# A change to a kernel

A Trainium2 kernel in Tile. Each change is traced through the code before it is run; then its result is given, and at the end why.

## The inputs

From the reference program:

~~~python
kernel_name = 'mk_adaln_d2_jaxref_r8_508d01'
~~~

The reference program's inputs, by name, type and shape:

~~~text
L0_attn_x: float32 [32, 256, 128]
L0_attn_Wq: float32 [128, 128]
L0_attn_bq: float32 [128]
L0_attn_Wk: float32 [128, 128]
L0_attn_bk: float32 [128]
L0_attn_Wv: float32 [128, 128]
L0_attn_bv: float32 [128]
L0_attn_Wo: float32 [128, 128]
L0_attn_bo: float32 [128]
L0_attn_slopes: float32 [16]
L0_ffn_router_weight: float32 [128, 16]
L0_ffn_gate_up_proj: float32 [16, 128, 128]
L0_ffn_gate_up_proj_bias: float32 [16, 128]
L0_ffn_down_proj: float32 [16, 64, 128]
L0_ffn_down_proj_bias: float32 [16, 128]
L0_c: float32 [32, 128]
L0_wmod: float32 [128, 768]
L1_attn_W_query: float32 [16, 128, 8]
L1_attn_W_key: float32 [16, 128, 8]
L1_attn_W_val: float32 [16, 128, 8]
L1_attn_W_out: float32 [16, 8, 128]
L1_ffn_router_w: float32 [16, 128]
L1_ffn_Wg: float32 [16, 128, 64]
L1_ffn_Wu: float32 [16, 128, 64]
L1_ffn_Wd: float32 [16, 64, 128]
L1_ffn_Sg: float32 [128, 256]
L1_ffn_Su: float32 [128, 256]
L1_ffn_Sd: float32 [256, 128]
L1_ffn_shared_gate_w: float32 [128, 1]
L1_c: float32 [32, 128]
L1_wmod: float32 [128, 768]
~~~

## The kernel

This version passes the check below.

~~~python
import math
from contextlib import ExitStack
import concourse.bass as bass
import concourse.tile as tile
from concourse import mybir
from concourse.masks import make_identity
from concourse._compat import with_exitstack
F32 = mybir.dt.float32
U32 = mybir.dt.uint32
AF = mybir.ActivationFunctionType
ALU = mybir.AluOpType
AX = mybir.AxisListType
PSUM = bass.MemoryType.PSUM
B, S, D = 32, 256, 128
H, HD = 16, 8
E, FI, FS = 16, 64, 256
EPS = 1e-5
P = 128
CB = 2
CT = CB * S
NT = CT // P
NCHUNK = B // CB
NQ = S // P
G, J, R = 4, 4, 32
R_ROW, R_COL = HD, HD + 1
NPAIR = E // 2
ALPHA, LIMIT = 1.702, 7.0
V_BQ, V_BK, V_SQ, V_SK, V_KONE, V_QONE, V_BO, V_BG, V_BU, V_SG = 0, 4, 8, 12, 16, 17, 18, 19, 27, 35
NVEC = 36
@with_exitstack
def two_layers(
    ctx: ExitStack,
    tc: tile.TileContext,
    x: bass.AP,
    cT0: bass.AP,
    cT1: bass.AP,
    wmod0: bass.AP,
    wmod1: bass.AP,
    vecs: bass.AP,
    bv: bass.AP,
    sel: bass.AP,
    wq0: bass.AP,
    wk0: bass.AP,
    wv0: bass.AP,
    wo0: bass.AP,
    wr0: bass.AP,
    wg0: bass.AP,
    wu0: bass.AP,
    wd0: bass.AP,
    bd0: bass.AP,
    wq1: bass.AP,
    wk1: bass.AP,
    wv1: bass.AP,
    wo1: bass.AP,
    wr1: bass.AP,
    wg1: bass.AP,
    wu1: bass.AP,
    wd1: bass.AP,
    sg1: bass.AP,
    su1: bass.AP,
    sd1: bass.AP,
    out: bass.AP,
):
    nc = tc.nc
    scale = 1.0 / math.sqrt(HD)
    const = ctx.enter_context(tc.tile_pool(name="const", bufs=1))
    def loaded(name, src, shape, eng=None):
        t = const.tile(shape, F32, tag=name, name=name)
        (eng or nc.sync).dma_start(t, src)
        return t
    xs = []
    def load_x(c):
        t = const.tile([P, NT, D], F32, tag=f"x{c}", name=f"x{c}")
        nc.sync.dma_start(t, x[c * CB : (c + 1) * CB].rearrange("b (t p) f -> p (b t) f", p=P))
        xs.append(t)
    load_x(0)
    vec = loaded("vec", vecs, [P, NVEC], nc.scalar)
    wq = [loaded("wq0", wq0, [P, G * P])]
    wk = [loaded("wk0", wk0, [P, G * P])]
    wv = [loaded("wv0", wv0, [P, D])]
    bvb = const.tile([P, D], F32, tag="bvb", name="bvb")
    nc.sync.dma_start(bvb, bv.partition_broadcast(P))
    wo = [loaded("wo0", wo0, [P, D])]
    wr = [loaded("wr0", wr0, [P, E])]
    for c in range(1, NCHUNK):
        load_x(c)
    sel_sb = loaded("sel", sel, [E, NPAIR * P])
    wg = [loaded("wg0", wg0, [P, E * FI])]
    wu = [loaded("wu0", wu0, [P, E * FI])]
    wd = [loaded("wd0", wd0, [P, NPAIR * D])]
    bd = loaded("bd0", bd0, [E, D])
    wq.append(loaded("wq1", wq1, [P, G * P]))
    wk.append(loaded("wk1", wk1, [P, G * P]))
    wv.append(loaded("wv1", wv1, [P, D]))
    wo.append(loaded("wo1", wo1, [P, D]))
    wr.append(loaded("wr1", wr1, [P, E]))
    wg.append(loaded("wg1", wg1, [P, E * FI]))
    wu.append(loaded("wu1", wu1, [P, E * FI]))
    wd.append(loaded("wd1", wd1, [P, NPAIR * D]))
    sg = loaded("sg1", sg1, [P, FS])
    su = loaded("su1", su1, [P, FS])
    sd = loaded("sd1", sd1, [P, 2, D])
    ident = const.tile([P, P], F32, tag="ident", name="ident")
    make_identity(nc, ident)
    mhalf = const.tile([P, NT], F32, tag="mhalf", name="mhalf")
    nc.gpsimd.memset(mhalf, -0.5)
    pos = const.tile([P, S], F32, tag="pos", name="pos")
    nc.gpsimd.iota(pos, [[1, S]], base=0, channel_multiplier=0, allow_small_or_imprecise_dtypes=True)
    iota_e = const.tile([P, NT, E], F32, tag="iota_e", name="iota_e")
    nc.gpsimd.iota(iota_e, [[0, NT], [1, E]], base=0, channel_multiplier=0, allow_small_or_imprecise_dtypes=True)
    vaug = []
    for i in range(2):
        t = const.tile([P, NQ, H, R], F32, tag=f"vaug{i}", name=f"vaug{i}")
        nc.gpsimd.memset(t, 0.0)
        nc.gpsimd.memset(t[:, :, :, HD : HD + 1], 1.0)
        vaug.append(t)
    mpad = []
    for g in range(G):
        t = const.tile([P, NQ, J, R], F32, tag=f"mpad{g}", name=f"mpad{g}")
        nc.gpsimd.memset(t, 0.0)
        mpad.append(t)
    nslope = const.tile([P, G], F32, tag="nslope", name="nslope")
    nc.vector.tensor_scalar(nslope, vec[:, V_SQ : V_SQ + G], -1.0, None, ALU.mult)
    bqs = const.tile([P, G], F32, tag="bqs", name="bqs")
    nc.vector.tensor_scalar(
        bqs, vec[:, V_BQ : V_BQ + G], scale, vec[:, V_QONE : V_QONE + 1], ALU.mult, ALU.add
    )
    bks = const.tile([P, G], F32, tag="bks", name="bks")
    nc.vector.tensor_scalar(
        bks, vec[:, V_BK : V_BK + G], vec[:, V_KONE : V_KONE + 1], None, ALU.add
    )
    qadd = const.tile([P, G, S], F32, tag="qadd", name="qadd")
    kadd = const.tile([P, G, S], F32, tag="kadd", name="kadd")
    for g in range(G):
        nc.vector.tensor_scalar(
            qadd[:, g, :], pos, nslope[:, g : g + 1], bqs[:, g : g + 1], ALU.mult, ALU.add
        )
        nc.vector.tensor_scalar(
            kadd[:, g, :], pos, vec[:, V_SK + g : V_SK + g + 1], bks[:, g : g + 1], ALU.mult, ALU.add
        )
    sgw = const.tile([P, P], F32, tag="sgw", name="sgw")
    nc.vector.tensor_copy(sgw, vec[:, V_SG : V_SG + 1].to_broadcast([P, P]))
    mods = []
    with tc.tile_pool(name="mod", bufs=2) as mp, tc.tile_pool(name="modp", bufs=2, space=PSUM) as mpp:
        for l in range(2):
            ct = mp.tile([P, B], F32, tag="ct", name=f"ct{l}")
            nc.scalar.dma_start(ct, (cT0, cT1)[l])
            wm = mp.tile([P, 6 * D], F32, tag="wm", name=f"wm{l}")
            nc.scalar.dma_start(wm, (wmod0, wmod1)[l])
            sig = mp.tile([P, B], F32, tag="sig", name=f"sig{l}")
            nc.scalar.activation(sig, ct, AF.Sigmoid)
            act = mp.tile([P, B], F32, tag="silu", name=f"silu{l}")
            nc.vector.tensor_tensor(act, ct, sig, ALU.mult)
            ps = mpp.tile([P, 6, B], F32, tag="ps", name=f"modps{l}")
            for k in range(6):
                nc.tensor.matmul(
                    ps[:, k, :], wm[:, k * D : (k + 1) * D], act, start=True, stop=True
                )
            m = const.tile([P, 6, B], F32, tag=f"mod{l}", name=f"mod{l}")
            nc.vector.tensor_copy(m, ps)
            for k in (1, 4):
                nc.vector.tensor_scalar(m[:, k, :], m[:, k, :], 1.0, None, ALU.add)
            for k in (2, 5):
                sgn = mp.tile([P, B], F32, tag="sgn", name=f"sgn{l}_{k}")
                nc.vector.tensor_scalar(sgn, m[:, k, :], 0.0, 2.0, ALU.is_ge, ALU.mult)
                neg = mp.tile([P, B], F32, tag="neg", name=f"neg{l}_{k}")
                nc.vector.tensor_scalar(neg, m[:, k, :], -1.0, 0.25, ALU.mult, ALU.max)
                mag = mp.tile([P, B], F32, tag="mag", name=f"mag{l}_{k}")
                nc.vector.tensor_tensor(mag, m[:, k, :], neg, ALU.max)
                nc.vector.scalar_tensor_tensor(m[:, k, :], sgn, -1.0, mag, ALU.add, ALU.mult)
            mods.append(m)
    gabo = const.tile([P, B], F32, tag="gabo", name="gabo")
    nc.vector.tensor_scalar(gabo, mods[0][:, 2, :], vec[:, V_BO : V_BO + 1], None, ALU.mult)
    h2s = [const.tile([P, CT], F32, tag=f"h2_{c}", name=f"h2_{c}") for c in range(NCHUNK)]
    scs = [const.tile([P, NT, E], F32, tag=f"sc_{c}", name=f"sc_{c}") for c in range(NCHUNK)]
    def per_seq(t, i):
        return t[:, i * S : (i + 1) * S]
    def norm_mod(c, l, k, hT, pools, u):
        work, small, mm = pools
        st = small.tile([P, NT, 6], F32, tag="st", name=f"st{u}")
        mv = small.tile([P, NT, 2], F32, tag="mv", name=f"mv{u}")
        for t in range(NT):
            nc.vector.bn_stats(st[:, t, :], xs[c][:, t, :])
            nc.vector.bn_aggr(mv[:, t, :], st[:, t, :])
        ve = small.tile([P, NT], F32, tag="ve", name=f"ve{u}")
        nc.vector.tensor_scalar(ve, mv[:, :, 1], EPS, None, ALU.add)
        rstd = small.tile([P, NT], F32, tag="rstd", name=f"rstd{u}")
        nc.gpsimd.tensor_tensor(rstd, ve, mhalf, ALU.pow)
        xn = work.tile([P, NT, D], F32, tag="xn", name=f"xn{u}")
        ps = mm.tile([P, CT], F32, tag="mm", name=f"xnT{u}")
        for t in range(NT):
            nc.vector.tensor_scalar(
                xn[:, t, :], xs[c][:, t, :], mv[:, t, 0:1], rstd[:, t : t + 1], ALU.subtract, ALU.mult
            )
            nc.tensor.transpose(ps[:, t * P : (t + 1) * P], xn[:, t, :], ident)
        for i in range(CB):
            b = c * CB + i
            nc.scalar.activation(
                per_seq(hT, i),
                per_seq(ps, i),
                AF.Identity,
                bias=mods[l][:, k, b : b + 1],
                scale=mods[l][:, k + 1, b : b + 1],
            )
    def residual(c, l, k, yT, bias, pools, u):
        work, _, mm = pools
        y2 = work.tile([P, CT], F32, tag="xn", name=f"y2{u}")
        for i in range(CB):
            b = c * CB + i
            nc.scalar.activation(
                per_seq(y2, i),
                per_seq(yT, i),
                AF.Identity,
                bias=0.0 if bias is None else bias[:, b : b + 1],
                scale=mods[l][:, k, b : b + 1],
            )
        back = mm.tile([P, NT, P], F32, tag="mm", name=f"back{u}")
        for t in range(NT):
            nc.tensor.transpose(back[:, t, :], y2[:, t * P : (t + 1) * P], ident)
        nc.vector.tensor_tensor(xs[c], back, xs[c], ALU.add)
    def router(c, l, pools, u):
        _, small, mm = pools
        lp = mm.tile([P, NT, E], F32, tag="mm", name=f"lp{u}")
        for t in range(NT):
            nc.tensor.matmul(
                lp[:, t, :], h2s[c][:, t * P : (t + 1) * P], wr[l], start=True, stop=True
            )
        val = small.tile([P, NT, E], F32, tag="val", name=f"val{u}")
        if l == 0:
            nc.vector.tensor_copy(val, lp)
        else:
            lg = small.tile([P, NT, E], F32, tag="lg", name=f"lg{u}")
            nc.vector.tensor_copy(lg, lp)
            mx = small.tile([P, NT, 1], F32, tag="mx", name=f"mx{u}")
            nc.vector.tensor_reduce(mx[:, :, 0], lg, AX.X, ALU.max)
            nc.vector.tensor_tensor(lg, lg, mx.to_broadcast([P, NT, E]), ALU.subtract)
            ex = small.tile([P, NT, E], F32, tag="ex", name=f"ex{u}")
            nc.scalar.activation(ex, lg, AF.Exp)
            sm = small.tile([P, NT, 1], F32, tag="sm", name=f"sm{u}")
            nc.vector.tensor_reduce(sm[:, :, 0], ex, AX.X, ALU.add)
            nc.vector.reciprocal(sm, sm)
            nc.vector.tensor_tensor(val, ex, sm.to_broadcast([P, NT, E]), ALU.mult)
        m8 = small.tile([P, NT, 8], F32, tag="m8", name=f"m8{u}")
        i8 = small.tile([P, NT, 8], U32, tag="i8", name=f"i8{u}")
        for t in range(NT):
            nc.vector.max(m8[:, t, :], val[:, t, :])
            nc.vector.max_index(i8[:, t, :], m8[:, t, :], val[:, t, :])
        ix = small.tile([P, NT, 2], F32, tag="ix", name=f"ix{u}")
        nc.vector.tensor_copy(ix, i8[:, :, 0:2])
        w = small.tile([P, NT, 2], F32, tag="w", name=f"w{u}")
        rs = small.tile([P, NT, 1], F32, tag="rs", name=f"rs{u}")
        if l == 0:
            d = small.tile([P, NT, 2], F32, tag="d", name=f"d{u}")
            nc.vector.tensor_tensor(
                d, m8[:, :, 0:2], m8[:, :, 0:1].to_broadcast([P, NT, 2]), ALU.subtract
            )
            top = small.tile([P, NT, 2], F32, tag="top", name=f"top{u}")
            nc.scalar.activation(top, d, AF.Exp)
        else:
            top = m8
        nc.vector.tensor_tensor(rs, top[:, :, 0:1], top[:, :, 1:2], ALU.add)
        nc.vector.reciprocal(rs, rs)
        nc.vector.tensor_tensor(w, top[:, :, 0:2], rs.to_broadcast([P, NT, 2]), ALU.mult)
        oh = [small.tile([P, NT, E], F32, tag=f"oh{n}", name=f"oh{n}{u}") for n in range(2)]
        for n in range(2):
            nc.vector.tensor_tensor(
                oh[n], iota_e, ix[:, :, n : n + 1].to_broadcast([P, NT, E]), ALU.is_equal
            )
            nc.gpsimd.tensor_tensor(
                oh[n], oh[n], w[:, :, n : n + 1].to_broadcast([P, NT, E]), ALU.mult
            )
        nc.gpsimd.tensor_tensor(scs[c], oh[0], oh[1], ALU.add)
    def attention_phase(l):
        with (
            tc.tile_pool(name=f"aw{l}", bufs=2) as work,
            tc.tile_pool(name=f"as{l}", bufs=2) as small,
            tc.tile_pool(name=f"ae{l}", bufs=3) as expp,
            tc.tile_pool(name=f"psc{l}", bufs=2, space=PSUM) as psc,
            tc.tile_pool(name=f"ppv{l}", bufs=2, space=PSUM) as ppv,
            tc.tile_pool(name=f"pmm{l}", bufs=2, space=PSUM) as mm,
        ):
            pools = (work, small, mm)
            def start(c):
                u = f"_a{l}_{c}"
                hT = work.tile([P, CT], F32, tag="hT", name=f"hT{u}")
                norm_mod(c, l, 0, hT, pools, u)
                qa = work.tile([P, G, CT], F32, tag="qa", name=f"qa{u}")
                ka = work.tile([P, G, CT], F32, tag="ka", name=f"ka{u}")
                for g in range(G):
                    for wt, to, add in ((wq, qa, qadd), (wk, ka, kadd)):
                        ps = mm.tile([P, CT], F32, tag="mm", name=f"qk{u}")
                        nc.tensor.matmul(
                            ps, wt[l][:, g * P : (g + 1) * P], hT, start=True, stop=True
                        )
                        mul = scale if to is qa else 1.0
                        if l == 0:
                            nc.vector.scalar_tensor_tensor(
                                to[:, g, :].rearrange("p (i s) -> p i s", i=CB),
                                ps.rearrange("p (i s) -> p i s", i=CB),
                                mul,
                                add[:, g : g + 1, :].to_broadcast([P, CB, S]),
                                ALU.mult,
                                ALU.add,
                            )
                        elif to is qa:
                            nc.scalar.mul(to[:, g, :], ps, mul)
                        else:
                            nc.scalar.activation(
                                to[:, g, :], ps, AF.Identity, bias=vec[:, V_KONE : V_KONE + 1]
                            )
                vp = mm.tile([P, NT, D], F32, tag="mm", name=f"vp{u}")
                for t in range(NT):
                    nc.tensor.matmul(
                        vp[:, t, :], hT[:, t * P : (t + 1) * P], wv[l], start=True, stop=True
                    )
                for i in range(CB):
                    for n in range(NQ):
                        to = vaug[i][:, n, :, 0:HD]
                        of = vp[:, i * NQ + n, :].rearrange("p (h d) -> p h d", h=H)
                        if l == 0:
                            nc.vector.tensor_tensor(
                                to, of, bvb.rearrange("p (h d) -> p h d", h=H), ALU.add
                            )
                        else:
                            nc.vector.tensor_copy(to, of)
                return qa, ka
            def maxima(qa, ka, i, g, half, u):
                sc = psc.tile([P, 2, NQ * S], F32, tag="sc", name=f"s1{u}_{g}_{half}")
                for n in range(NQ):
                    for jj in range(2):
                        r = slice((2 * half + jj) * R, (2 * half + jj + 1) * R)
                        q0 = i * S + n * P
                        nc.tensor.matmul(
                            sc[:, jj, n * S : (n + 1) * S],
                            qa[r, g, q0 : q0 + P],
                            ka[r, g, i * S : (i + 1) * S],
                            start=True,
                            stop=True,
                        )
                to = mpad[g][:, :, 2 * half : 2 * half + 2, R_ROW].rearrange("p n j -> p j n")
                nc.vector.tensor_reduce(
                    to, sc.rearrange("p j (n s) -> p j n s", n=NQ), AX.X, ALU.max, negate=True
                )
            def shifted(qa, i, g, u):
                ps = mm.tile([P, CT], F32, tag="mm", name=f"mT{u}_{g}")
                for n in range(NQ):
                    nc.tensor.transpose(
                        ps[:, n * P : (n + 1) * P], mpad[g][:, n].rearrange("p j r -> p (j r)"), ident
                    )
                q2 = work.tile([P, S], F32, tag="q2", name=f"q2{u}_{g}")
                nc.vector.tensor_tensor(q2, ps[:, :S], qa[:, g, i * S : (i + 1) * S], ALU.add)
                return q2
            def weigh(q2, ka, i, g, half, pv, u):
                sc = psc.tile([P, 2, NQ * S], F32, tag="sc", name=f"s2{u}_{g}_{half}")
                for n in range(NQ):
                    for jj in range(2):
                        r = slice((2 * half + jj) * R, (2 * half + jj + 1) * R)
                        k0 = i * S + n * P
                        nc.tensor.matmul(
                            sc[:, jj, n * S : (n + 1) * S],
                            ka[r, g, k0 : k0 + P],
                            q2[r, :],
                            start=True,
                            stop=True,
                        )
                ex = expp.tile([P, 2, NQ * S], F32, tag="ex", name=f"ex{u}_{g}_{half}")
                nc.scalar.activation(ex, sc, AF.Exp)
                for n in range(NQ):
                    for jj in range(2):
                        j = 2 * half + jj
                        nc.tensor.matmul(
                            pv[j * R : (j + 1) * R, g % 2, :],
                            vaug[i][:, n, g * J + j, :],
                            ex[:, jj, n * S : (n + 1) * S],
                            start=(n == 0),
                            stop=(n == NQ - 1),
                        )
            def attend(qa, ka, i, ctxT, u):
                cu = work.tile([P, G, S], F32, tag="cu", name=f"cu{u}")
                for half in range(2):
                    maxima(qa, ka, i, 0, half, u)
                pv = None
                for g in range(G):
                    q2 = shifted(qa, i, g, u)
                    if g % 2 == 0:
                        pv = ppv.tile([P, 2, S], F32, tag="pv", name=f"pv{u}_{g}")
                    for half in range(2):
                        if g + 1 < G:
                            maxima(qa, ka, i, g + 1, half, u)
                        weigh(q2, ka, i, g, half, pv, u)
                    if g % 2 == 1:
                        nc.scalar.copy(cu[:, g - 1 : g + 1, :], pv)
                cx = work.tile([P, NQ, D], F32, tag="cx", name=f"cx{u}")
                for n in range(NQ):
                    tp = mm.tile([P, H, R], F32, tag="mm", name=f"tp{u}_{n}")
                    for g in range(G):
                        nc.tensor.transpose(
                            tp[:, g * J : (g + 1) * J, :].rearrange("p j r -> p (j r)"),
                            cu[:, g, n * P : (n + 1) * P],
                            ident,
                        )
                    rec = small.tile([P, H, 1], F32, tag="rec", name=f"rec{u}_{n}")
                    nc.vector.reciprocal(rec, tp[:, :, HD : HD + 1])
                    nc.vector.tensor_tensor(
                        cx[:, n, :].rearrange("p (h d) -> p h d", h=H),
                        tp[:, :, 0:HD],
                        rec.to_broadcast([P, H, HD]),
                        ALU.mult,
                    )
                ps = mm.tile([P, CT], F32, tag="mm", name=f"cT{u}")
                for n in range(NQ):
                    nc.tensor.transpose(ps[:, n * P : (n + 1) * P], cx[:, n, :], ident)
                nc.scalar.copy(per_seq(ctxT, i), ps[:, :S])
            for c in range(NCHUNK):
                qa, ka = start(c)
                u = f"_a{l}_{c}"
                ctxT = work.tile([P, CT], F32, tag="ctxT", name=f"ctxT{u}")
                for i in range(CB):
                    attend(qa, ka, i, ctxT, f"{u}_{i}")
                yT = mm.tile([P, CT], F32, tag="mm", name=f"yT{u}")
                nc.tensor.matmul(yT, wo[l], ctxT, start=True, stop=True)
                residual(c, l, 2, yT, gabo if l == 0 else None, pools, u)
                norm_mod(c, l, 3, h2s[c], pools, f"_b{l}_{c}")
                router(c, l, pools, u)
    def expert_phase(l):
        with (
            tc.tile_pool(name=f"fw{l}", bufs=2) as work,
            tc.tile_pool(name=f"fe{l}", bufs=3) as ew,
            tc.tile_pool(name=f"pgu{l}", bufs=2, space=PSUM) as pgu,
            tc.tile_pool(name=f"po{l}", bufs=1, space=PSUM) as po,
            tc.tile_pool(name=f"pfm{l}", bufs=1, space=PSUM) as mm,
        ):
            pools = (work, None, mm)
            def up(wt, p, c, tag, u):
                ps = pgu.tile([P, CT], F32, tag=tag, name=f"{tag}{u}")
                nc.tensor.matmul(ps, wt[:, p * P : (p + 1) * P], h2s[c], start=True, stop=True)
                return ps
            def weight(p, scT, u):
                ps = pgu.tile([P, CT], F32, tag="bc", name=f"bc{u}")
                nc.tensor.matmul(ps, sel_sb[:, p * P : (p + 1) * P], scT, start=True, stop=True)
                return ps
            def pair_clamped(c, p, scT, u):
                gp = up(wg[0], p, c, "g", u)
                upp = up(wu[0], p, c, "u", u)
                bc = weight(p, scT, u)
                g1 = ew.tile([P, CT], F32, tag="g1", name=f"g1{u}")
                nc.vector.tensor_scalar(
                    g1, gp, vec[:, V_BG + p : V_BG + p + 1], LIMIT, ALU.add, ALU.min
                )
                s = ew.tile([P, CT], F32, tag="s", name=f"s{u}")
                nc.scalar.activation(s, g1, AF.Sigmoid, scale=ALPHA)
                u1 = ew.tile([P, CT], F32, tag="u1", name=f"u1{u}")
                nc.scalar.activation(u1, upp, AF.Identity, bias=vec[:, V_BU + p : V_BU + p + 1])
                nc.gpsimd.tensor_scalar(u1, u1, LIMIT, -LIMIT, ALU.min, ALU.max)
                nc.gpsimd.tensor_tensor(s, g1, s, ALU.mult)
                a = ew.tile([P, CT], F32, tag="a", name=f"a{u}")
                nc.vector.scalar_tensor_tensor(a, u1, 1.0, s, ALU.add, ALU.mult)
                nc.vector.tensor_tensor(a, bc, a, ALU.mult)
                return a
            def gated(wgt, wut, c, p, u):
                gp = up(wgt, p, c, "g", u)
                upp = up(wut, p, c, "u", u)
                s = ew.tile([P, CT], F32, tag="s", name=f"s{u}")
                nc.scalar.activation(s, gp, AF.Sigmoid)
                a = ew.tile([P, CT], F32, tag="a", name=f"a{u}")
                nc.vector.tensor_tensor(a, gp, s, ALU.mult)
                nc.vector.tensor_tensor(a, upp, a, ALU.mult)
                return a
            def pair_gated(c, p, scT, u):
                bc = weight(p, scT, u)
                a = gated(wg[1], wu[1], c, p, u)
                nc.vector.tensor_tensor(a, bc, a, ALU.mult)
                return a
            for c in range(NCHUNK):
                u = f"_f{l}_{c}"
                sp = mm.tile([P, CT], F32, tag="mm", name=f"sp{u}")
                for t in range(NT):
                    nc.tensor.transpose(sp[:E, t * P : (t + 1) * P], scs[c][:, t, :], ident)
                scT = work.tile([E, CT], F32, tag="scT", name=f"scT{u}")
                nc.scalar.copy(scT, sp[:E, :])
                oT = po.tile([P, CT], F32, tag="oT", name=f"oT{u}")
                if l == 0:
                    nc.tensor.matmul(oT, bd, scT, start=True, stop=False)
                else:
                    zp = pgu.tile([P, CT], F32, tag="bc", name=f"zp{u}")
                    nc.tensor.matmul(zp, sgw, h2s[c], start=True, stop=True)
                    z = work.tile([P, CT], F32, tag="z", name=f"z{u}")
                    nc.scalar.activation(z, zp, AF.Sigmoid)
                    for n in range(FS // P):
                        a = gated(sg, su, c, n, f"{u}_s{n}")
                        nc.gpsimd.tensor_tensor(a, a, z, ALU.mult)
                        nc.tensor.matmul(oT, sd[:, n, :], a, start=(n == 0), stop=False)
                for p in range(NPAIR):
                    a = (pair_clamped if l == 0 else pair_gated)(c, p, scT, f"{u}_{p}")
                    nc.tensor.matmul(
                        oT, wd[l][:, p * D : (p + 1) * D], a, start=False, stop=(p == NPAIR - 1)
                    )
                residual(c, l, 5, oT, None, pools, u)
                if l == 1:
                    nc.sync.dma_start(
                        out[c * CB : (c + 1) * CB].rearrange("b (t p) f -> p (b t) f", p=P), xs[c]
                    )
    for l in range(2):
        attention_phase(l)
        expert_phase(l)
def _laid_out(d):
    import numpy as np
    f = {k: np.asarray(v) for k, v in d.items()}
    c = np.ascontiguousarray
    def heads(w):
        o = np.zeros((w.shape[0], G, J, R), np.float32)
        o[..., :HD] = w.reshape(w.shape[0], G, J, HD)
        return o.reshape(w.shape[0], G * P)
    def rows(v):
        return heads(v[None]).reshape(G, P).T
    def at(r, v):
        o = np.zeros((J, R, G), np.float32)
        o[:, r, :] = np.broadcast_to(v, (H,)).reshape(G, J).T
        return o.reshape(P, G)
    def down(w):
        return c(w.reshape(NPAIR, 2 * FI, D).transpose(1, 0, 2)).reshape(P, NPAIR * D)
    def wide(w):
        return c(w.transpose(1, 0, 2)).reshape(D, -1)
    vec = np.zeros((P, NVEC), np.float32)
    vec[:, V_BQ : V_BQ + G] = rows(f["L0_attn_bq"])
    vec[:, V_BK : V_BK + G] = rows(f["L0_attn_bk"])
    vec[:, V_SQ : V_SQ + G] = at(R_ROW, f["L0_attn_slopes"])
    vec[:, V_SK : V_SK + G] = at(R_COL, f["L0_attn_slopes"])
    vec[:, V_KONE] = at(R_ROW, np.float32(1))[:, 0]
    vec[:, V_QONE] = at(R_COL, np.float32(1))[:, 0]
    vec[:, V_BO] = f["L0_attn_bo"]
    gub = f["L0_ffn_gate_up_proj_bias"]
    vec[:, V_BG : V_BG + NPAIR] = gub[:, ::2].reshape(NPAIR, P).T
    vec[:, V_BU : V_BU + NPAIR] = gub[:, 1::2].reshape(NPAIR, P).T
    vec[:, V_SG] = f["L1_ffn_shared_gate_w"][:, 0]
    sel = np.zeros((NPAIR, 2, FI, E), np.float32)
    for p in range(NPAIR):
        for e in range(2):
            sel[p, e, :, 2 * p + e] = 1.0
    gu = f["L0_ffn_gate_up_proj"]
    return {
        "x": c(f["L0_attn_x"]),
        "cT0": c(f["L0_c"].T),
        "cT1": c(f["L1_c"].T),
        "wmod0": c(f["L0_wmod"]),
        "wmod1": c(f["L1_wmod"]),
        "vecs": vec,
        "bv": c(f["L0_attn_bv"]),
        "sel": c(sel.reshape(NPAIR * P, E).T),
        "wq0": heads(c(f["L0_attn_Wq"].T)),
        "wk0": heads(c(f["L0_attn_Wk"].T)),
        "wv0": c(f["L0_attn_Wv"].T),
        "wo0": c(f["L0_attn_Wo"].T),
        "wr0": c(f["L0_ffn_router_weight"]),
        "wg0": wide(gu[:, :, ::2]),
        "wu0": wide(gu[:, :, 1::2]),
        "wd0": down(f["L0_ffn_down_proj"]),
        "bd0": c(f["L0_ffn_down_proj_bias"]),
        "wq1": heads(wide(f["L1_attn_W_query"])),
        "wk1": heads(wide(f["L1_attn_W_key"])),
        "wv1": wide(f["L1_attn_W_val"]),
        "wo1": c(f["L1_attn_W_out"].reshape(H * HD, D)),
        "wr1": c(f["L1_ffn_router_w"].T),
        "wg1": wide(f["L1_ffn_Wg"]),
        "wu1": wide(f["L1_ffn_Wu"]),
        "wd1": down(f["L1_ffn_Wd"]),
        "sg1": c(f["L1_ffn_Sg"]),
        "su1": c(f["L1_ffn_Su"]),
        "sd1": c(f["L1_ffn_Sd"].reshape(2, P, D).transpose(1, 0, 2)),
    }
def kernel(**inputs):
    import concourse.bacc as _bacc
    import concourse.tile as _tile
    from concourse import mybir as _mybir
    from concourse.bass_utils import run_bass_kernel_spmd as _run
    nc = _bacc.Bacc("TRN2", target_bir_lowering=False, num_devices=1)
    arrays, args = {}, {}
    for name, a in _laid_out(inputs).items():
        arrays[f"in_{name}_dram"] = a
        args[name] = nc.dram_tensor(
            f"in_{name}_dram", a.shape, _mybir.dt.from_np(a.dtype), kind="ExternalInput"
        ).ap()
    args["out"] = nc.dram_tensor("out_0_dram", (B, S, D), F32, kind="ExternalOutput").ap()
    with _tile.TileContext(nc) as tc:
        two_layers(tc, **args)
    r = _run(nc, [arrays], core_ids=[0])
    return r.results[0]["out_0_dram"]
~~~

## The check

Each version is built for the chip and then run in the instruction-level simulator with its race detector on. The run must end, and the outputs must be finite and agree with the reference within bounds. A version can fail by a data race, a semaphore race, a deadlock, NaN or inf, wrong values, a read of memory that it has not written, or a refusal by the build. The simulator fills memory that was never written with NaN and refuses most reads of bytes that still belong to an earlier tile. Tile gives a tile its slot at its first write; tiles of one tag take their slots in the order in which the code first writes them, while other ready work may be reordered; a deadlock over slots is found when the kernel is built.

## Change 1, to the kernel above

~~~diff
--- before.py
+++ after.py
@@ -21,12 +21,13 @@
 NT = CT // P
 NCHUNK = B // CB
 NQ = S // P
-G, J, R = 4, 4, 32
-R_ROW, R_COL = HD, HD + 1
+SG, J, A, R = 2, 4, 2, 32
+R_ROW, R_COL = A * HD, A * HD + 2
 NPAIR = E // 2
 ALPHA, LIMIT = 1.702, 7.0
-V_BQ, V_BK, V_SQ, V_SK, V_KONE, V_QONE, V_BO, V_BG, V_BU, V_SG = 0, 4, 8, 12, 16, 17, 18, 19, 27, 35
-NVEC = 36
+V_BQ, V_BK, V_SK, V_KONES, V_KMASK, V_KONE, V_QONE, V_BO = 0, 2, 4, 6, 7, 9, 11, 12
+V_BG, V_BU, V_SG = 13, 21, 29
+NVEC = 30
 @with_exitstack
 def two_layers(
     ctx: ExitStack,
@@ -75,8 +76,8 @@
         xs.append(t)
     load_x(0)
     vec = loaded("vec", vecs, [P, NVEC], nc.scalar)
-    wq = [loaded("wq0", wq0, [P, G * P])]
-    wk = [loaded("wk0", wk0, [P, G * P])]
+    wq = [loaded("wq0", wq0, [P, SG * P])]
+    wk = [loaded("wk0", wk0, [P, SG * P])]
     wv = [loaded("wv0", wv0, [P, D])]
     bvb = const.tile([P, D], F32, tag="bvb", name="bvb")
     nc.sync.dma_start(bvb, bv.partition_broadcast(P))
@@ -89,8 +90,8 @@
     wu = [loaded("wu0", wu0, [P, E * FI])]
     wd = [loaded("wd0", wd0, [P, NPAIR * D])]
     bd = loaded("bd0", bd0, [E, D])
-    wq.append(loaded("wq1", wq1, [P, G * P]))
-    wk.append(loaded("wk1", wk1, [P, G * P]))
+    wq.append(loaded("wq1", wq1, [P, SG * P]))
+    wk.append(loaded("wk1", wk1, [P, SG * P]))
     wv.append(loaded("wv1", wv1, [P, D]))
     wo.append(loaded("wo1", wo1, [P, D]))
     wr.append(loaded("wr1", wr1, [P, E]))
@@ -110,31 +111,26 @@
     nc.gpsimd.iota(iota_e, [[0, NT], [1, E]], base=0, channel_multiplier=0, allow_small_or_imprecise_dtypes=True)
     vaug = []
     for i in range(2):
-        t = const.tile([P, NQ, H, R], F32, tag=f"vaug{i}", name=f"vaug{i}")
+        t = const.tile([P, NT, SG * J, A, R], F32, tag=f"vaug{i}", name=f"vaug{i}")
         nc.gpsimd.memset(t, 0.0)
-        nc.gpsimd.memset(t[:, :, :, HD : HD + 1], 1.0)
+        for a in range(A):
+            nc.gpsimd.memset(t[:, :, :, a, R_ROW + a : R_ROW + a + 1], 1.0)
         vaug.append(t)
     mpad = []
-    for g in range(G):
-        t = const.tile([P, NQ, J, R], F32, tag=f"mpad{g}", name=f"mpad{g}")
+    for i in range(2):
+        t = const.tile([P, NQ, J, R], F32, tag=f"mpad{i}", name=f"mpad{i}")
         nc.gpsimd.memset(t, 0.0)
         mpad.append(t)
-    nslope = const.tile([P, G], F32, tag="nslope", name="nslope")
-    nc.vector.tensor_scalar(nslope, vec[:, V_SQ : V_SQ + G], -1.0, None, ALU.mult)
-    bqs = const.tile([P, G], F32, tag="bqs", name="bqs")
+    bqs = const.tile([P, SG], F32, tag="bqs", name="bqs")
     nc.vector.tensor_scalar(
-        bqs, vec[:, V_BQ : V_BQ + G], scale, vec[:, V_QONE : V_QONE + 1], ALU.mult, ALU.add
+        bqs, vec[:, V_BQ : V_BQ + SG], scale, vec[:, V_QONE : V_QONE + 1], ALU.mult, ALU.add
     )
-    bks = const.tile([P, G], F32, tag="bks", name="bks")
+    bks = const.tile([P, SG], F32, tag="bks", name="bks")
     nc.vector.tensor_scalar(
-        bks, vec[:, V_BK : V_BK + G], vec[:, V_KONE : V_KONE + 1], None, ALU.add
+        bks, vec[:, V_BK : V_BK + SG], vec[:, V_KONES : V_KONES + 1], None, ALU.add
     )
-    qadd = const.tile([P, G, S], F32, tag="qadd", name="qadd")
-    kadd = const.tile([P, G, S], F32, tag="kadd", name="kadd")
-    for g in range(G):
-        nc.vector.tensor_scalar(
-            qadd[:, g, :], pos, nslope[:, g : g + 1], bqs[:, g : g + 1], ALU.mult, ALU.add
-        )
+    kadd = const.tile([P, SG, S], F32, tag="kadd", name="kadd")
+    for g in range(SG):
         nc.vector.tensor_scalar(
             kadd[:, g, :], pos, vec[:, V_SK + g : V_SK + g + 1], bks[:, g : g + 1], ALU.mult, ALU.add
         )
@@ -274,154 +270,241 @@
         with (
             tc.tile_pool(name=f"aw{l}", bufs=2) as work,
             tc.tile_pool(name=f"as{l}", bufs=2) as small,
-            tc.tile_pool(name=f"ae{l}", bufs=3) as expp,
-            tc.tile_pool(name=f"psc{l}", bufs=2, space=PSUM) as psc,
-            tc.tile_pool(name=f"ppv{l}", bufs=2, space=PSUM) as ppv,
-            tc.tile_pool(name=f"pmm{l}", bufs=2, space=PSUM) as mm,
+            tc.tile_pool(name=f"ae{l}", bufs=5) as expp,
+            tc.tile_pool(name=f"psc{l}", bufs=3, space=PSUM) as psc,
+            tc.tile_pool(name=f"ppv{l}", bufs=1, space=PSUM) as ppv,
+            tc.tile_pool(name=f"pmm{l}", bufs=1, space=PSUM) as mm,
+            tc.manual_schedule(engines={mybir.EngineType.PE}),
         ):
             pools = (work, small, mm)
-            def start(c):
+            qas, kas, q2s, exs, pvs, cus, ctxs = {}, {}, {}, {}, {}, {}, {}
+            def unit(t):
+                b, w = divmod(t, 4)
+                c, w2 = divmod(b, CB * SG)
+                return c, w2 // SG, w2 % SG, w // 2, w % 2
+            NU = NCHUNK * CB * SG * 4
+            def pre(c):
                 u = f"_a{l}_{c}"
                 hT = work.tile([P, CT], F32, tag="hT", name=f"hT{u}")
                 norm_mod(c, l, 0, hT, pools, u)
-                qa = work.tile([P, G, CT], F32, tag="qa", name=f"qa{u}")
-                ka = work.tile([P, G, CT], F32, tag="ka", name=f"ka{u}")
-                for g in range(G):
-                    for wt, to, add in ((wq, qa, qadd), (wk, ka, kadd)):
-                        ps = mm.tile([P, CT], F32, tag="mm", name=f"qk{u}")
-                        nc.tensor.matmul(
-                            ps, wt[l][:, g * P : (g + 1) * P], hT, start=True, stop=True
+                yield
+                qa = work.tile([P, SG, CT], F32, tag="qa", name=f"qa{u}")
+                ps = psc.tile([P, SG, CT], F32, tag="sc", name=f"qp{u}")
+                for g in range(SG):
+                    nc.tensor.matmul(
+                        ps[:, g, :], wq[l][:, g * P : (g + 1) * P], hT, start=True, stop=True
+                    )
+                if l == 0:
+                    for g in range(SG):
+                        nc.scalar.activation(
+                            qa[:, g, :], ps[:, g, :], AF.Identity, bias=bqs[:, g : g + 1], scale=scale
                         )
-                        mul = scale if to is qa else 1.0
-                        if l == 0:
-                            nc.vector.scalar_tensor_tensor(
-                                to[:, g, :].rearrange("p (i s) -> p i s", i=CB),
-                                ps.rearrange("p (i s) -> p i s", i=CB),
-                                mul,
-                                add[:, g : g + 1, :].to_broadcast([P, CB, S]),
-                                ALU.mult,
-                                ALU.add,
-                            )
-                        elif to is qa:
-                            nc.scalar.mul(to[:, g, :], ps, mul)
-                        else:
-                            nc.scalar.activation(
-                                to[:, g, :], ps, AF.Identity, bias=vec[:, V_KONE : V_KONE + 1]
-                            )
+                else:
+                    nc.scalar.mul(qa, ps, scale)
+                qas[c] = qa
+                yield
+                kr = work.tile([P, SG, CT], F32, tag="kr", name=f"kr{u}")
+                ka = work.tile([P, A, SG, CT], F32, tag="ka", name=f"ka{u}")
+                ps = psc.tile([P, SG, CT], F32, tag="sc", name=f"kp{u}")
+                for g in range(SG):
+                    nc.tensor.matmul(
+                        ps[:, g, :], wk[l][:, g * P : (g + 1) * P], hT, start=True, stop=True
+                    )
+                if l == 0:
+                    nc.vector.tensor_tensor(
+                        kr.rearrange("p g (i s) -> p g i s", i=CB),
+                        ps.rearrange("p g (i s) -> p g i s", i=CB),
+                        kadd.rearrange("p g (i s) -> p g i s", i=1).to_broadcast([P, SG, CB, S]),
+                        ALU.add,
+                    )
+                else:
+                    nc.scalar.copy(kr, ps)
+                for a in range(A):
+                    mask = vec[:, V_KMASK + a : V_KMASK + a + 1]
+                    if l == 0:
+                        nc.gpsimd.tensor_scalar(ka[:, a], kr, mask, None, ALU.mult)
+                    else:
+                        nc.gpsimd.tensor_scalar(
+                            ka[:, a], kr, mask, vec[:, V_KONE + a : V_KONE + a + 1], ALU.mult, ALU.add
+                        )
+                kas[c] = ka
+                yield
                 vp = mm.tile([P, NT, D], F32, tag="mm", name=f"vp{u}")
                 for t in range(NT):
                     nc.tensor.matmul(
                         vp[:, t, :], hT[:, t * P : (t + 1) * P], wv[l], start=True, stop=True
                     )
-                for i in range(CB):
-                    for n in range(NQ):
-                        to = vaug[i][:, n, :, 0:HD]
-                        of = vp[:, i * NQ + n, :].rearrange("p (h d) -> p h d", h=H)
-                        if l == 0:
-                            nc.vector.tensor_tensor(
-                                to, of, bvb.rearrange("p (h d) -> p h d", h=H), ALU.add
-                            )
-                        else:
-                            nc.vector.tensor_copy(to, of)
-                return qa, ka
-            def maxima(qa, ka, i, g, half, u):
-                sc = psc.tile([P, 2, NQ * S], F32, tag="sc", name=f"s1{u}_{g}_{half}")
+                for a in range(A):
+                    to = vaug[c % 2][:, :, :, a, a * HD : (a + 1) * HD]
+                    of = vp.rearrange("p t (g a d) -> p t g a d", a=A, d=HD)[:, :, :, a, :]
+                    if l == 0:
+                        nc.vector.tensor_tensor(
+                            to,
+                            of,
+                            bvb.rearrange("p (t g a d) -> p t g a d", t=1, a=A, d=HD)[
+                                :, :, :, a, :
+                            ].to_broadcast([P, NT, SG * J, HD]),
+                            ALU.add,
+                        )
+                    else:
+                        nc.scalar.copy(to, of)
+                yield
+            def maxima_parts(t):
+                c, i, s, a, half = unit(t)
+                sc = psc.tile([P, 2, NQ * S], F32, tag="sc", name=f"s1_{l}_{t}")
+                todo = []
                 for n in range(NQ):
                     for jj in range(2):
                         r = slice((2 * half + jj) * R, (2 * half + jj + 1) * R)
                         q0 = i * S + n * P
-                        nc.tensor.matmul(
-                            sc[:, jj, n * S : (n + 1) * S],
-                            qa[r, g, q0 : q0 + P],
-                            ka[r, g, i * S : (i + 1) * S],
-                            start=True,
-                            stop=True,
+                        todo.append(
+                            (
+                                sc[:, jj, n * S : (n + 1) * S],
+                                qas[c][r, s, q0 : q0 + P],
+                                kas[c][r, a, s, i * S : (i + 1) * S],
+                            )
                         )
-                to = mpad[g][:, :, 2 * half : 2 * half + 2, R_ROW].rearrange("p n j -> p j n")
-                nc.vector.tensor_reduce(
-                    to, sc.rearrange("p j (n s) -> p j n s", n=NQ), AX.X, ALU.max, negate=True
-                )
-            def shifted(qa, i, g, u):
-                ps = mm.tile([P, CT], F32, tag="mm", name=f"mT{u}_{g}")
+                def after():
+                    to = mpad[(t // 4) % 2][:, :, 2 * half : 2 * half + 2, R_ROW + a]
+                    nc.vector.tensor_reduce(
+                        to.rearrange("p n j -> p j n"),
+                        sc.rearrange("p j (n s) -> p j n s", n=NQ),
+                        AX.X,
+                        ALU.max,
+                        negate=True,
+                    )
+                return todo, after
+            def shifted(b):
+                c, i, s, _, _ = unit(4 * b)
+                ps = mm.tile([P, CT], F32, tag="mm", name=f"mT_{l}_{b}")
                 for n in range(NQ):
                     nc.tensor.transpose(
-                        ps[:, n * P : (n + 1) * P], mpad[g][:, n].rearrange("p j r -> p (j r)"), ident
-                    )
-                q2 = work.tile([P, S], F32, tag="q2", name=f"q2{u}_{g}")
-                nc.vector.tensor_tensor(q2, ps[:, :S], qa[:, g, i * S : (i + 1) * S], ALU.add)
-                return q2
-            def weigh(q2, ka, i, g, half, pv, u):
-                sc = psc.tile([P, 2, NQ * S], F32, tag="sc", name=f"s2{u}_{g}_{half}")
+                        ps[:, n * P : (n + 1) * P],
+                        mpad[b % 2][:, n].rearrange("p j r -> p (j r)"),
+                        ident,
+                    )
+                q2 = work.tile([P, S], F32, tag="q2", name=f"q2_{l}_{b}")
+                nc.vector.tensor_tensor(q2, ps[:, :S], qas[c][:, s, i * S : (i + 1) * S], ALU.add)
+                q2s[b] = q2
+            def weigh_parts(t):
+                c, i, s, a, half = unit(t)
+                half = 1 - half
+                sc = psc.tile([P, 2, NQ * S], F32, tag="sc", name=f"s2_{l}_{t}")
+                todo = []
                 for n in range(NQ):
                     for jj in range(2):
                         r = slice((2 * half + jj) * R, (2 * half + jj + 1) * R)
                         k0 = i * S + n * P
+                        todo.append(
+                            (
+                                sc[:, jj, n * S : (n + 1) * S],
+                                kas[c][r, a, s, k0 : k0 + P],
+                                q2s[t // 4][r, :],
+                            )
+                        )
+                def after():
+                    ex = expp.tile([P, 2, NQ * S], F32, tag="ex", name=f"ex_{l}_{t}")
+                    nc.scalar.activation(ex, sc, AF.Exp)
+                    exs[t] = ex
+                return todo, after
+            def values(t):
+                c, i, s, a, _ = unit(t)
+                if s == 0 and a == 0:
+                    pvs[c, i] = ppv.tile([P, SG, S], F32, tag="pv", name=f"pv_{l}_{c}_{i}")
+                for n in range(NQ):
+                    for j in range(J):
+                        ex = exs[t if j < 2 else t - 1]
                         nc.tensor.matmul(
-                            sc[:, jj, n * S : (n + 1) * S],
-                            ka[r, g, k0 : k0 + P],
-                            q2[r, :],
-                            start=True,
-                            stop=True,
+                            pvs[c, i][j * R : (j + 1) * R, s, :],
+                            vaug[c % 2][:, i * NQ + n, s * J + j, a, :],
+                            ex[:, j % 2, n * S : (n + 1) * S],
+                            start=(a == 0 and n == 0),
+                            stop=(a == 1 and n == NQ - 1),
                         )
-                ex = expp.tile([P, 2, NQ * S], F32, tag="ex", name=f"ex{u}_{g}_{half}")
-                nc.scalar.activation(ex, sc, AF.Exp)
+            def post_seq(c, i):
+                u = f"_a{l}_{c}_{i}"
+                if i == 0:
+                    ctxs[c] = work.tile([P, CT], F32, tag="ctxT", name=f"ctxT_a{l}_{c}")
+                cu = work.tile([P, SG, S], F32, tag="cu", name=f"cu{u}")
+                nc.scalar.copy(cu, pvs[c, i])
+                cus[c, i] = cu
+            def post_seq_rest(c, i):
+                u = f"_a{l}_{c}_{i}"
+                cu = cus[c, i]
+                tp = mm.tile([P, NQ * SG * J, R], F32, tag="mm", name=f"tp{u}")
                 for n in range(NQ):
-                    for jj in range(2):
-                        j = 2 * half + jj
-                        nc.tensor.matmul(
-                            pv[j * R : (j + 1) * R, g % 2, :],
-                            vaug[i][:, n, g * J + j, :],
-                            ex[:, jj, n * S : (n + 1) * S],
-                            start=(n == 0),
-                            stop=(n == NQ - 1),
-                        )
-            def attend(qa, ka, i, ctxT, u):
-                cu = work.tile([P, G, S], F32, tag="cu", name=f"cu{u}")
-                for half in range(2):
-                    maxima(qa, ka, i, 0, half, u)
-                pv = None
-                for g in range(G):
-                    q2 = shifted(qa, i, g, u)
-                    if g % 2 == 0:
-                        pv = ppv.tile([P, 2, S], F32, tag="pv", name=f"pv{u}_{g}")
-                    for half in range(2):
-                        if g + 1 < G:
-                            maxima(qa, ka, i, g + 1, half, u)
-                        weigh(q2, ka, i, g, half, pv, u)
-                    if g % 2 == 1:
-                        nc.scalar.copy(cu[:, g - 1 : g + 1, :], pv)
-                cx = work.tile([P, NQ, D], F32, tag="cx", name=f"cx{u}")
-                for n in range(NQ):
-                    tp = mm.tile([P, H, R], F32, tag="mm", name=f"tp{u}_{n}")
-                    for g in range(G):
+                    for g in range(SG):
+                        m = (n * SG + g) * J
                         nc.tensor.transpose(
-                            tp[:, g * J : (g + 1) * J, :].rearrange("p j r -> p (j r)"),
+                            tp[:, m : m + J, :].rearrange("p j r -> p (j r)"),
                             cu[:, g, n * P : (n + 1) * P],
                             ident,
                         )
-                    rec = small.tile([P, H, 1], F32, tag="rec", name=f"rec{u}_{n}")
-                    nc.vector.reciprocal(rec, tp[:, :, HD : HD + 1])
-                    nc.vector.tensor_tensor(
-                        cx[:, n, :].rearrange("p (h d) -> p h d", h=H),
-                        tp[:, :, 0:HD],
-                        rec.to_broadcast([P, H, HD]),
-                        ALU.mult,
-                    )
+                rec = small.tile([P, NQ * SG * J, A, 1], F32, tag="rec", name=f"rec{u}")
+                nc.vector.reciprocal(rec[:, :, :, 0], tp[:, :, R_ROW : R_ROW + A])
+                cx = work.tile([P, NQ * SG * J, A, HD], F32, tag="cx", name=f"cx{u}")
+                nc.vector.tensor_tensor(
+                    cx,
+                    tp[:, :, 0 : A * HD].rearrange("p g (a d) -> p g a d", a=A),
+                    rec.to_broadcast([P, NQ * SG * J, A, HD]),
+                    ALU.mult,
+                )
+                yield
                 ps = mm.tile([P, CT], F32, tag="mm", name=f"cT{u}")
                 for n in range(NQ):
-                    nc.tensor.transpose(ps[:, n * P : (n + 1) * P], cx[:, n, :], ident)
-                nc.scalar.copy(per_seq(ctxT, i), ps[:, :S])
-            for c in range(NCHUNK):
-                qa, ka = start(c)
+                    nc.tensor.transpose(
+                        ps[:, n * P : (n + 1) * P],
+                        cx[:, n * SG * J : (n + 1) * SG * J].rearrange("p g a d -> p (g a d)"),
+                        ident,
+                    )
+                nc.scalar.copy(per_seq(ctxs[c], i), ps[:, :S])
+                yield
+            def post(c):
                 u = f"_a{l}_{c}"
-                ctxT = work.tile([P, CT], F32, tag="ctxT", name=f"ctxT{u}")
-                for i in range(CB):
-                    attend(qa, ka, i, ctxT, f"{u}_{i}")
                 yT = mm.tile([P, CT], F32, tag="mm", name=f"yT{u}")
-                nc.tensor.matmul(yT, wo[l], ctxT, start=True, stop=True)
+                nc.tensor.matmul(yT, wo[l], ctxs[c], start=True, stop=True)
                 residual(c, l, 2, yT, gabo if l == 0 else None, pools, u)
+                yield
                 norm_mod(c, l, 3, h2s[c], pools, f"_b{l}_{c}")
+                yield
                 router(c, l, pools, u)
+                yield
+            ahead = 6
+            for _ in pre(0):
+                pass
+            before, behind = [], []
+            def one(queue):
+                while queue:
+                    try:
+                        next(queue[0])
+                        return
+                    except StopIteration:
+                        queue.pop(0)
+            for t in range(-ahead, NU + 4):
+                if t >= 0 and t % 16 == 0 and t // 16 + 1 < NCHUNK:
+                    before.append(pre(t // 16 + 1))
+                m1, after1 = maxima_parts(t + ahead) if t + ahead < NU else ([], None)
+                m2, after2 = weigh_parts(t) if 0 <= t < NU else ([], None)
+                for n in range(NQ):
+                    for out_, lhs, rhs in m1[2 * n : 2 * n + 2] + m2[2 * n : 2 * n + 2]:
+                        nc.tensor.matmul(out_, lhs, rhs, start=True, stop=True)
+                if after1:
+                    after1()
+                if after2:
+                    after2()
+                if 1 <= t <= NU and (t - 1) % 2 == 1:
+                    values(t - 1)
+                    if (t - 1) % 8 == 7:
+                        c, i = unit(t - 1)[:2]
+                        post_seq(c, i)
+                        behind.append(post_seq_rest(c, i))
+                        if i == CB - 1:
+                            behind.append(post(c))
+                if (t + ahead) % 4 == 0 and 4 <= t + ahead <= NU:
+                    shifted((t + ahead) // 4 - 1)
+                one(before if before and t % 2 == 1 else behind)
+            while behind:
+                one(behind)
     def expert_phase(l):
         with (
             tc.tile_pool(name=f"fw{l}", bufs=2) as work,
@@ -508,26 +591,36 @@
     f = {k: np.asarray(v) for k, v in d.items()}
     c = np.ascontiguousarray
     def heads(w):
-        o = np.zeros((w.shape[0], G, J, R), np.float32)
-        o[..., :HD] = w.reshape(w.shape[0], G, J, HD)
-        return o.reshape(w.shape[0], G * P)
+        o = np.zeros((w.shape[0], SG, J, R), np.float32)
+        o[..., : A * HD] = w.reshape(w.shape[0], SG, J, A * HD)
+        return o.reshape(w.shape[0], SG * P)
     def rows(v):
-        return heads(v[None]).reshape(G, P).T
-    def at(r, v):
-        o = np.zeros((J, R, G), np.float32)
-        o[:, r, :] = np.broadcast_to(v, (H,)).reshape(G, J).T
-        return o.reshape(P, G)
+        return heads(v[None]).reshape(SG, P).T
+    def at(r, v, of=range(A)):
+        o = np.zeros((J, R, SG), np.float32)
+        v = np.broadcast_to(v, (H,)).reshape(SG, J, A)
+        for a in of:
+            o[:, r + a, :] = v[:, :, a].T
+        return o.reshape(P, SG)
+    def mask(a):
+        o = np.zeros((J, R), np.float32)
+        o[:, a * HD : (a + 1) * HD] = 1.0
+        o[:, [R_ROW + a, R_COL + a]] = 1.0
+        return o.reshape(P)
     def down(w):
         return c(w.reshape(NPAIR, 2 * FI, D).transpose(1, 0, 2)).reshape(P, NPAIR * D)
     def wide(w):
         return c(w.transpose(1, 0, 2)).reshape(D, -1)
     vec = np.zeros((P, NVEC), np.float32)
-    vec[:, V_BQ : V_BQ + G] = rows(f["L0_attn_bq"])
-    vec[:, V_BK : V_BK + G] = rows(f["L0_attn_bk"])
-    vec[:, V_SQ : V_SQ + G] = at(R_ROW, f["L0_attn_slopes"])
-    vec[:, V_SK : V_SK + G] = at(R_COL, f["L0_attn_slopes"])
-    vec[:, V_KONE] = at(R_ROW, np.float32(1))[:, 0]
-    vec[:, V_QONE] = at(R_COL, np.float32(1))[:, 0]
+    one = np.float32(1)
+    vec[:, V_BQ : V_BQ + SG] = rows(f["L0_attn_bq"])
+    vec[:, V_BK : V_BK + SG] = rows(f["L0_attn_bk"])
+    vec[:, V_SK : V_SK + SG] = at(R_COL, f["L0_attn_slopes"])
+    vec[:, V_KONES] = at(R_ROW, one)[:, 0]
+    for a in range(A):
+        vec[:, V_KMASK + a] = mask(a)
+        vec[:, V_KONE + a] = at(R_ROW, one, [a])[:, 0]
+    vec[:, V_QONE] = at(R_COL, one)[:, 0]
     vec[:, V_BO] = f["L0_attn_bo"]
     gub = f["L0_ffn_gate_up_proj_bias"]
     vec[:, V_BG : V_BG + NPAIR] = gub[:, ::2].reshape(NPAIR, P).T
~~~

### Trace

1. The hunks, in order.
   - Constants: `SG, J, A, R = 2, 4, 2, 32`, `R_ROW, R_COL = 16, 18`, and new `vec` columns with `NVEC = 30`.
   - `wq`/`wk` shrink to `[P, 256]`.
   - `vaug` becomes `[P, NT, 8, 2, 32]`. Two `mpad` tiles replace four. `qadd` and `nslope` go, and `kadd` is `[P, 2, S]`.
   - Attention phase: `expp` 5 buffers, `psc` 3, `ppv` 1, `mm` 1, and `manual_schedule` on PE. `pre`, `maxima_parts`, `shifted`, `weigh_parts`, `values`, `post_seq`, `post_seq_rest` and `post` are driven by one loop.
   - `_laid_out`: `heads`, `at`, `mask` and the `vec` columns.

2. Columns of `vec`: BQ 0-1, BK 2-3, SK 4-5, KONES 6, KMASK 7-8, KONE 9-10, QONE 11, BO 12, BG 13-20, BU 21-28, SG 29. No overlap, and 30 in all. `V_SQ` is gone and its only reader, `nslope`, is gone too. `pos` still feeds `kadd`.

3. PSUM: an `sc` tile is 2*512 fp32 = 2 banks, times 3 = 6. `pv` is `[P, 2, 256]`, 1 bank. `mm` is 1 bank, and `tp` is 16*32 = 512 fp32, exactly one bank. Total 8 of 8.

4. SBUF, in bytes per partition.
   - Const: x 32768, h2 32768, scs 4096, wq/wk 4096, wv/wo/bvb/wr 2688, sel 4096, wg/wu/wd 24576, bd 512, sg/su/sd 3072, ident/pos/iota/mhalf 1808, vaug 16384, mpad 2048, kadd 2048, sgw 512, mods 1536, gabo/vec/bqs/bks 264. Sum 133272.
   - Work per buffer: ka 8192, qa 4096, kr 4096, hT, xn, cu and ctxT 2048 each, q2 and cx 1024 each = 26624, doubled 53248.
   - `ex` 5*4096 = 20480. Small tiles in layer 1 are about 1936*2 = 3872.
   - Total about 210872, plus a few hundred of padding. The Trainium skill (SBUF page) gives about 208 KiB = 212992 usable. The margin is near 2 KB. The old layout sums as a cross-check: const 137392, work 57344, `ex` 12288, small about 3750, so about 210800. Growth is about 100 bytes. It fits.

5. Is the head packing right? Head h = (s*4+j)*2+a. `heads` puts dims of a=0 in rows 0-7 and of a=1 in rows 8-15 of each 32-row strip. `mask(a)` keeps rows 8a..8a+7, 16+a and 18+a.
   Layer 0, q: rows 16 and 17 are 0 and rows 18 and 19 are 1 through `bqs`. k: rows 16, 17 are 1 through `V_KONES`, and rows 18+a are slope*pos. With the mask, the maxima score is q·k + slope*pos_k. The old term -slope*pos_q is constant along the keys, so the softmax removes it, and the stored maximum is taken over the same score. `q2` adds -max in row 16+a, and `ka[a]` has 1 there and 0 in the other head's row. Correct.
   Layer 1: k rows 16, 17 start as 0, and `V_KONE + a` adds 1 to row 16+a only. q rows 18, 19 are 0. Correct.

6. Values. `vaug[..., a, a*HD:(a+1)*HD]` holds V and column 16+a holds 1, with zeros elsewhere from the memset. Accumulating a=0 and a=1 gives context rows 0-15 and sums in rows 16, 17. `rec` reads `tp[:, :, 16:18]`. `cx` per n is 8*2*8 = 128 features in head order. The index `i * NQ + n` agrees with `vp`'s t.

7. Are accumulation flags broken in the `pv` bank? For s=0, `values(1)` starts (a=0, n=0) and `values(3)` stops (a=1, n=1). s=1 begins at `values(5)`. Within one call the four j are four different quadrants. The PSUM page has `first_mm` clear bank × written quadrants, so a start for s=1 clears only bits of finished sums. No open group is hit.

8. Which `ex` does a call read? t=0 gives unit half 0, flipped to half 1, so j=2,3. t=1 gives j=0,1. `values(1)` takes `exs[1]` for j<2 and `exs[0]` otherwise, with `j % 2` as the bank. Correct.

9. Do different row tiles write one bank? At t=0, m1 is unit 6, half 0, strips 0 and 1; m2 is half 1, strips 2 and 3. Each strip has its own bank: two in one `sc` tile and two in the other. For n=1 the same strip returns to the same bank. At t=1 the halves swap but the tiles are new, and a reused slot follows its evacuation. The row-tile collision warned of on the PSUM page does not arise.

10. Loop, first trips. t=-6 emits maxima 0 after all of `pre(0)`. t=-2 has t+6=4, so maxima 4 goes out first, into `mpad[1]`, and `shifted(0)` reads `mpad[0]`. t=0 uses `q2s[0]`, present. `mpad[0]` is rewritten by unit 8 at t=2, after that read. Both a rows and both halves are written before each `shifted`.

11. Middle trips, chunk c. `pre(c+1)` steps at 16c+1, +3, +5, +7, and maxima of chunk c+1 begin at 16c+10. `qas`, `kas` exist. `ka[c+1]` takes the slot of `ka[c-1]`, last read by weigh 16c-1. `vaug[(c+1)%2]` is rewritten at 16c+7, after `values(16c-1)` issued at 16c, and Tile tracks that dependence. `q2[b]` is written at 4b-2 and last read at 4b+3; `q2[b+2]` comes at 4b+6, so two slots suffice.

12. With PE order fixed, can a slot wait close a cycle? `mm` has one buffer, so the question is whether any `mm` tile stays open across a `yield` or another allocation. xnT, vp, mT, tp, cT and lp are each evacuated before the next. In `residual`, `y2` reads yT before `back` is first written. `pv(c, 0)` is copied by `post_seq` at t=16c+8, and the next `pv` starts at 16c+10. `psc` needs two tiles open, and has three. `ex` needs two or three of five. In code order every reuse follows all readers, so PE never waits on its own later work.

13. Queue and tail. Each chunk adds 7 `behind` steps. Eight even trips plus odd ones at 11, 13, 15 serve them. `cu` and `ctxT` stay within two live tiles. t=250 does `shifted(63)`, t=256 does `values(255)` and `post_seq(15, 1)`, and `while behind` drains the rest.

14. Operands. The bias add has three free dims, with `bvb` at step 0 over t. The `kadd` add has steps 256, 0, 1. `cx` has 16, 2, 8. Each is within three free dims, as in the `s3s3d3_tt` form. In the masking into `ka`, GpSimd's tensor input is only `kr`, in SBUF, and in layer 1 its two pointer scalars are both fp32. Each two-input DVE op has at most one PSUM input. The body of `manual_schedule` is not among the printed lines; nothing shown makes its use illegal.

15. Weighing: no fault was found. The riskiest new access is the single `mm` bank under fixed PE order, closed by each helper evacuating its tile before yielding, as in `nc.vector.tensor_tensor(q2, ps[:, :S], ...)`. The remaining doubts are the 2 KB SBUF margin and the builder's treatment of the new scheduling context. The forecast is a pass.

Verdict before the run: it passes the check (chance of passing: 85 in 100).

### Result

The version passed the check.

## Why change 1 passed

A near version was refused by the build:

~~~text
ValueError: Not enough space for pool "ae0" with 24 kb per partition, max_allocated=0 in MemoryType.SB. There was 22.6875 kb per partition left
  Pool allocated at kernel.py:273
  line 678, in kernel: two_layers(tc, **args)
~~~

From that version to this one:

~~~diff
--- before.py
+++ after.py
@@ -271,5 +271,5 @@
             tc.tile_pool(name=f"aw{l}", bufs=2) as work,
             tc.tile_pool(name=f"as{l}", bufs=2) as small,
-            tc.tile_pool(name=f"ae{l}", bufs=6) as expp,
+            tc.tile_pool(name=f"ae{l}", bufs=5) as expp,
             tc.tile_pool(name=f"psc{l}", bufs=3, space=PSUM) as psc,
             tc.tile_pool(name=f"ppv{l}", bufs=1, space=PSUM) as ppv,
~~~

SBUF space is where this version could most easily break. Rule, from the message: a pool's slots must fit in the bytes left when it is allocated. One `ex` tile is `[P, 2, NQ * S]` in F32, 2 * 512 * 4 = 4096 bytes per partition. Six slots make the 24 kb that pool "ae0" asked for, with 22.6875 kb left. `bufs=5` asks for 20 kb, so 2.6875 kb stays free in layer 0. The layer 1 small tiles take 960 bytes more (2 * 1936 against 2 * 1456), which still fits.

Room for five comes from this change: `qadd` goes, `kadd`, `mpad`, `wq` and `wk` shrink, and `qa` and `cu` halve. These pay for the doubled `vaug`, the new `kr` and the two further `ex` slots.

Five also suffice for the order: `values(t)` reads `exs[t]` and `exs[t-1]` one trip after the later is written, so two or three are live.

The fixed PE order over the one-slot `mm` pool holds because each `mm` tile is evacuated before another is first written; the near version does not test that. The packing is exact because `ka[:, a]` is masked per head and `R_ROW + a` carries each head's own maximum. The chip is not run.

The trace in hindsight. The forecast was right. Step 4 decided it: the 210872 bytes recount correctly for layer 1. The same sum for layer 0 is 209912, leaving about 2,900 bytes of about 212,800. The message implies 2752, so padding is under 200 bytes, as the step's "few hundred" allowed. False in step 4: "const 137392" for the old layout; the printed shapes give 137424, and its total of about 210800 stands. The result settles the doubts of step 15 on the margin and on `manual_schedule`, whose body step 14 noted as left out. Steps 10 to 13 recount correctly.

To carry over. When a rewrite trades constant tiles for more pool slots near the SBUF limit, add every tag times its `bufs` in bytes for each layer, and check how many slots the order really keeps live.
